# A change to a kernel

A Trainium2 kernel in raw Bass. Each change is traced through the code before it is run; then its result is given, and at the end why.

## The inputs

From the reference program:

~~~python
kernel_name = 'mk_xattn_ffn_d1_seqx_r4_ef2cb3'
~~~

The reference program's inputs, by name, type and shape:

~~~text
x: float32 [16, 256, 512]
fside_S2_0: float32 [256]
ctx_2048: float32 [16, 256, 512]
L0_xattn_k: float32 [32, 512]
L0_ffn_gate_w: float32 [64, 512]
L0_ffn_gate_up_proj: float32 [64, 512, 384]
L0_ffn_down_proj: float32 [64, 192, 512]
L0_ffn_shared_gate_w: float32 [384, 512]
L0_ffn_shared_up_w: float32 [384, 512]
L0_ffn_shared_down_w: float32 [512, 384]
~~~

## The kernel

This version passes the check below. Parts that the changes do not touch are left out, as marked.

~~~python
from contextlib import ExitStack
import numpy as np
import concourse.bass as bass
from concourse import mybir
F32 = mybir.dt.float32
F32R = mybir.dt.float32r
BF16 = mybir.dt.bfloat16
I32 = mybir.dt.int32
U32 = mybir.dt.uint32
ALU = mybir.AluOpType
ACT = mybir.ActivationFunctionType
AX = mybir.AxisListType
P = 128
B, D, L = 16, 256, 512
NH = 8
NT = D // NH
T = B * D
NC = L // P
E, K, CAP = 64, 6, 128
I = 192
SI = 2 * I
IH = I // 2
KVC = B * NH * NH
EPS = 1e-5
FLOOR = -87.3
OTHER, MARK = 1.0, 2.0
NW = 4
NG = 8
NY = 4
NP = 4
def build(nc, x, skip, ctx_in, k, gate_w, gate_up, down, sh_gate, sh_up, sh_down,
          c_sq, c_iota, c_rec, c_table, out):
    xn_rows = nc.dram_tensor("xn_rows", [T + CAP, L], F32, kind="Internal").ap()
    x1_rows = nc.dram_tensor("x1_rows", [T, L], F32, kind="Internal").ap()
    krev = nc.dram_tensor("krev", [NT, L + P], F32, kind="Internal").ap()
    table = nc.dram_tensor("table", [CAP * E, 2], F32, kind="Internal").ap()
    with ExitStack() as stack:
        def sb(name, shape, dt=F32):
            return stack.enter_context(nc.sbuf_tensor(name, shape, dt))
        def ps(name):
            return stack.enter_context(nc.psum_tensor(name, [P, 512], F32))
        def sem(name):
            return stack.enter_context(nc.semaphore(name))
# ... lines 44 to 102 left out
        hid = cT[:].rearrange("p s c n -> p s (c n)")[:, :, 0:SI]
        y = o[:].rearrange("p s c n -> p s (c n)")
        pos = z[:].rearrange("p s (t e) -> p (s t) e", e=E)
        prod = w[:, 0, 0:K * E].rearrange("p (k e) -> p k e", e=E)
        onehot = w[:, 1, 0:K * E].rearrange("p (k e) -> p k e", e=E)
        hT = gr[:, :, 0:2 * P].rearrange("p s (c n) -> p s c n", c=2)
        xg = [buf[:, s, :] for buf in (xt, ct, v, x1) for s in range(2)]
        eo = [y[:, 0, :], y[:, 1, :], w[:, 0, :], w[:, 1, :]]
        Y = [ps(f"Y{n}") for n in range(4)]
        TA, TB, OT, DX = ps("TA"), ps("TB"), ps("OT"), ps("DX")
        DN = [OT, DX]
        k_in, consts_in, small_in = sem("k_in"), sem("consts_in"), sem("small_in")
        gate_w_in, sh_gu_in, sh_down_in = sem("gate_w_in"), sem("sh_gu_in"), sem("sh_down_in")
        dve_setup, krev_ready, krev_out, pads_out = sem("dve_setup"), sem("krev_ready"), sem("krev_out"), sem("pads_out")
        dve_turn, pool_turn = sem("dve_turn"), sem("pool_turn")
        w_ps, w_sb = sem("w_ps"), sem("w_sb")
        tile_in, filter_in = [sem("tile_in0"), sem("tile_in1")], [sem("filter_in0"), sem("filter_in1")]
        ln1_mean, ln1_var, ln1_sd, ln1_rstd = sem("ln1_mean"), sem("ln1_var"), sem("ln1_sd"), sem("ln1_rstd")
        ln1_nb, ln2_nb, toep_lo, kvp_ready, kv_high = sem("ln1_nb"), sem("ln2_nb"), sem("toep_lo"), sem("kvp_ready"), sem("kv_high")
        skip_ready = sem("skip_ready")
        b_xT_lo, b_hT_lo, sh_lo = sem("b_xT_lo"), sem("b_hT_lo"), sem("sh_lo")
        v_ready, w_ready, g_ready = sem("v_ready"), sem("w_ready"), sem("g_ready")
        vT_ps, cT_ps, dx_ps, vT_sb, cT_sb = sem("vT_ps"), sem("cT_ps"), sem("dx_ps"), sem("vT_sb"), sem("cT_sb")
        kv_ready, kv_last, conv_done, z_done, o_done = sem("kv_ready"), sem("kv_last"), sem("conv_done"), sem("z_done"), sem("o_done")
        dc_ready, xr_ready, oT_ps, x1_ready = sem("dc_ready"), sem("xr_ready"), sem("oT_ps"), sem("x1_ready")
        ln2_stats, ln2_mv, ln2_sd, ln2_rstd = sem("ln2_stats"), sem("ln2_mv"), sem("ln2_sd"), sem("ln2_rstd")
        xn_ready, xT_ps, xT_sb, logit_ps = sem("xn_ready"), sem("xT_ps"), sem("xT_sb"), sem("logit_ps")
        x1_out, xn_out = [sem("x1_out0"), sem("x1_out1")], [sem("xn_out0"), sem("xn_out1")]
        max_ready, sc_ready, s8_ready, i8_ready = sem("max_ready"), sem("sc_ready"), sem("s8_ready"), sem("i8_ready")
        sc_kept, idx_ready, s6_ready, b_onehot = sem("sc_kept"), sem("idx_ready"), sem("s6_ready"), sem("b_onehot")
        sc_setup, marked_ready = sem("sc_setup"), sem("marked_ready")
        mask_ready, pre_ready = sem("mask_ready"), sem("pre_ready")
        pos_ps, pos_sb, exp_ready = sem("pos_ps"), sem("pos_sb"), sem("exp_ready")
        sums_ready, rinv_ready, rec_ready = sem("sums_ready"), sem("rinv_ready"), sem("rec_ready")
        prod_ready, pk_ready, slot_ready = sem("prod_ready"), sem("pk_ready"), sem("slot_ready")
        placed = [sem(f"placed{r}") for r in range(NP)]
        b_xn_in, b_x1_in = [sem("b_xn_in0"), sem("b_xn_in1")], [sem("b_x1_in0"), sem("b_x1_in1")]
        b_xT_ps, b_xT_sb, gate_ps, up_ps = sem("b_xT_ps"), sem("b_xT_sb"), sem("gate_ps"), sem("up_ps")
        b_silu, b_hid, b_hT_ps, b_hT_sb, b_down = sem("b_silu"), sem("b_hid"), sem("b_hT_ps"), sem("b_hT_sb"), sem("b_down")
        y_ready, y_out = sem("y_ready"), [sem("y_out0"), sem("y_out1")]
        table_in, idx_i_ready, idx_g_ready, idx_a_ready = sem("table_in"), sem("idx_i_ready"), sem("idx_g_ready"), sem("idx_a_ready")
        weights_in = [sem(f"weights_in{r}") for r in range(NW)]
        gathered = [sem(f"gathered{r}") for r in range(NG)]
        c_xT_ps, c_xT_sb, c_gu, c_silu = sem("c_xT_ps"), sem("c_xT_sb"), sem("c_gu"), sem("c_silu")
        c_hid, c_hT_ps, c_hT_sb, c_down = sem("c_hid"), sem("c_hT_ps"), sem("c_hT_sb"), sem("c_down")
        eo_ready, added = sem("eo_ready"), sem("added")
        def rows(dram, h):
            return dram.rearrange("(b h i) l -> h b i l", b=B, i=NH)[h]
        def landed(n, s, each):
            return (n - s) * (each // 2) + each
        def among(n, *numbers):
            return isinstance(n, int) and n in numbers
        x_f = x.rearrange("b d l -> (b d) l")
        c_f = ctx_in.rearrange("b d l -> (b d) l")
        skip_v = skip.rearrange("(h i) -> h i", i=NH)
        n_up = SI // P
        def weights(sp, e, r):
            sp.dma_start(ring[:, r, 0:NC * SI].rearrange("p (c n) -> p c n", c=NC),
                         gate_up[e].rearrange("(c p) n -> p c n", p=P)).then_inc(weights_in[r], 16)
            sp.dma_start(ring[0:IH, r, NC * SI:].rearrange("p (c n) -> p c n", c=2),
                         down[e].rearrange("(c p) n -> p c n", p=IH)).then_inc(weights_in[r], 16)
        turn_bank = [TB, DX, TB, TB, Y[0], Y[1], TB, Y[2], Y[3], TB, Y[2]]
        n_turn = 2 * NC + n_up
        def shared_part(n):
            if n < 2 * NC:
                c, g = n // 2, n % 2
                return sh_gu[:, :, c, g * SI:(g + 1) * SI], turn_bank[n][:, 0:SI]
            return sh_d[:, :, n - 2 * NC, :], turn_bank[n][:, :]
        block = stack.enter_context(nc.Block())
        @block.sync
        def _(sp):
            def load_rows(h, s):
                sp.dma_start(xt[:, s, :], rows(x_f, h)).then_inc(tile_in[s], 16)
                sp.dma_start(ct[:, s, :], rows(c_f, h)).then_inc(tile_in[s], 16)
            def load_filter(h, s):
                win = krev[h, 0:L]
                sp.dma_start(gr[:, s, :], bass.AP(win.tensor, win.offset, [[1, P], [1, L]])).then_inc(filter_in[s], 16)
                row = skip_v[h]
                sp.dma_start(skip_c[:, s, :], bass.AP(row.tensor, row.offset, [[0, B], [1, NH], [1, 1]])).then_inc(filter_in[s], 16)
            sp.dma_start(kin, k).then_inc(k_in, 16)
            load_rows(0, 0)
            sp.dma_start(sq[:, 0:4, :], c_sq).then_inc(consts_in, 16)
            sp.dma_start(gate_in[:], gate_w).then_inc(gate_w_in, 16)
            sp.wait_ge(dve_setup, 1)
            sp.wait_ge(krev_ready, 1)
            sp.dma_start(krev, kpad[:]).then_inc(krev_out, 16)
            load_rows(1, 1)
            sp.dma_start(iota[:], c_iota).then_inc(small_in, 16)
            sp.wait_ge(krev_out, 16)
            load_filter(0, 0)
            load_filter(1, 1)
            sp.dma_start(rec[:].rearrange("p t k c -> p (t k c)"), c_rec).then_inc(small_in, 16)
            sp.wait_ge(dve_setup, 3)
            sp.dma_start(table, c_table).then_inc(pads_out, 16)
            sp.dma_start(xn_rows[T:T + CAP, :], zeros[:]).then_inc(pads_out, 16)
            sp.dma_start(out[T:T + CAP, :], zeros[:]).then_inc(pads_out, 16)
            sp.dma_start(ring[:, 0, 0:n_up * L].rearrange("p (a l) -> p a l", a=n_up),
                         sh_gate.rearrange("(a p) l -> p a l", p=P)).then_inc(sh_gu_in, 16)
            sp.dma_start(ring[:, 1, 0:n_up * L].rearrange("p (a l) -> p a l", a=n_up),
                         sh_up.rearrange("(a p) l -> p a l", p=P)).then_inc(sh_gu_in, 16)
            sp.dma_start(ring[:, 2, 0:NC * SI].rearrange("p (a i) -> p a i", a=NC),
                         sh_down.rearrange("(a p) i -> p a i", p=P)).then_inc(sh_down_in, 16)
            def store(h, s):
                sp.wait_ge(x1_ready, h + 1)
                sp.dma_start(rows(x1_rows, h), x1[:, s, :]).then_inc(x1_out[s], 16)
                sp.wait_ge(xn_ready, h + 1)
                sp.dma_start(rows(xn_rows[0:T, :], h), xn[:, s, :]).then_inc(xn_out[s], 16)
            def iteration(h, s):
                if not among(h, NT - 3, NT - 2, NT - 1):
                    sp.wait_ge(xr_ready, h + 2)
                    sp.wait_ge(toep_lo, h + 2)
                    load_rows(h + 3, 1 - s)
                    load_filter(h + 3, 1 - s)
                if not among(h, 0):
                    store(h - 1, 1 - s)
            sp.wait_ge(xr_ready, 1)
            sp.wait_ge(toep_lo, 1)
            load_rows(2, 0)
            load_filter(2, 0)
            iteration(0, 0)
            iteration(1, 1)
            iteration(2, 0)
            with sp.Fori(0, 13) as i:
# ... lines 226 to 229 left out
            def b_load_xn(t, s):
                if among(t, 0, 1):
                    sp.wait_ge(xT_ps, NT - 1 + t)
                    sp.wait_ge(xn_out[s], NT // 2 * 16)
                else:
                    sp.wait_ge(b_xT_ps, t - 1)
                sp.dma_start(xn[:, s, :], rows(xn_rows[0:T, :], t)).then_inc(b_xn_in[s], 16)
            def b_load_x1(t, s):
                sp.wait_ge(x1_out[s], landed(t, s, 16))
                sp.dma_start(xr[:, s, :], rows(x1_rows, t)).then_inc(b_x1_in[s], 16)
            def b_store(t, s):
                sp.wait_ge(y_ready, t + 1)
                sp.dma_start(rows(out[0:T, :], t), y[:, s, :]).then_inc(y_out[s], 16)
# ... lines 243 to 247 left out
            def b_iteration(t, s, fetch_xn=True, fetch_x1=True, expert=None):
                if fetch_xn:
                    b_load_xn(t + 2, s)
                if expert is not None:
                    weights(sp, expert, expert)
                if not among(t, 0):
                    b_store(t - 1, 1 - s)
                    if fetch_x1:
                        b_load_x1(t + 1, 1 - s)
            b_iteration(0, 0)
            b_iteration(1, 1)
            sp.wait_ge(sh_lo, n_turn)
            for t in range(2, 2 + NW):
                b_iteration(t, t % 2, expert=t - 2)
# ... lines 262 to 272 left out
        def _(pe):
# ... lines 274 to 278 left out
            def transposes(h, s):
# ... lines 280 to 283 left out
                for c in range(NC):
                    last = pe.transpose(TB[:, c * P:(c + 1) * P], ct[:, s, c * P:(c + 1) * P], ident)
                last.then_inc(cT_ps, 1)
                pe.wait_ge(w_ready, h + 1)
                pe.wait_ge(skip_ready, h + 1)
                pe.matmul(DX[:, :], skip_b[:, s, :], w[:, s, :], start=True, stop=True).then_inc(dx_ps, 1)
            def conv(h, s, c, half):
                u = 2 * c + half
# ... lines 292 to 307 left out
            def turn_o(h, s):
                pe.wait_ge(o_done, h * 8 + 8)
                for c in range(NC):
                    last = pe.transpose(OT[:, c * P:(c + 1) * P], o[:, s, c, :], ident)
                last.then_inc(oT_ps, 1)
            def turn_xn(h, s):
                pe.wait_ge(xn_ready, h + 1)
                for c in range(NC):
                    last = pe.transpose(TA[:, c * P:(c + 1) * P], xn[:, s, c * P:(c + 1) * P], ident)
                last.then_inc(xT_ps, 1)
            def router(h, s):
                pe.wait_ge(xT_sb, h + 1)
                for c in range(NC):
                    last = pe.matmul(DX[:, 0:E], xT[:, s, c, :], gateT[:, c, :], start=(c == 0), stop=(c == NC - 1))
                last.then_inc(logit_ps, 1)
            def turn_weights(n):
                if n == 0:
                    pe.wait_ge(cT_sb, NT)
                elif n == 1:
                    pe.wait_ge(sc_ready, NT - 2)
                    pe.wait_ge(dc_ready, NT)
                elif n in (4, 5):
                    pe.wait_ge(z_done, 8 * (NT - 1) + n + 1)
                elif n in (7, 8):
                    pe.wait_ge(z_done, 8 * (NT - 1) + n)
                else:
                    before = max(m for m in range(n) if turn_bank[m] is turn_bank[n])
                    pe.wait_ge(sh_lo, before + 1)
                if n < 2 * NC:
                    c, g = n // 2, n % 2
                    pe.wait_ge(sh_gu_in, 32)
                    for a in range(n_up):
                        last = pe.transpose(turn_bank[n][:, a * P:(a + 1) * P],
                                            ring[:, g, a * L + c * P:a * L + (c + 1) * P], ident)
                else:
                    a = n - 2 * NC
                    pe.wait_ge(sh_down_in, 16)
                    for c in range(NC):
                        last = pe.transpose(turn_bank[n][:, c * P:(c + 1) * P],
                                            ring[:, 2, c * SI + a * P:c * SI + (a + 1) * P], ident)
                last.then_inc(w_ps, 1)
            def iteration(h, s):
# ... lines 350 to 354 left out
                if among(h, NT - 1):
                    turn_weights(0)
                conv(h, s, 1, 1)
                if among(h, NT - 1):
                    turn_weights(1)
                if not among(h, NT - 1):
                    pe.wait_ge(vT_sb, h + 1)
# ... lines 362 to 368 left out
                if among(h, NT - 1):
                    turn_weights(2)
                if not among(h, 0):
                    if not among(h, NT - 1):
# ... lines 373 to 375 left out
                if among(h, NT - 1):
                    turn_weights(3)
                if not among(h, 0):
                    if not among(h, NT - 1):
                        pe.wait_ge(dc_ready, h + 2)
                    else:
                        pe.wait_ge(sh_lo, 2)
                    router(h - 1, 1 - s)
                conv(h, s, 3, 1)
# ... lines 385 to 387 left out
                iteration(h, h % 2)
            with pe.Fori(0, 13) as i:
                iteration(i * 2 + 3, 1)
                iteration(i * 2 + 4, 0)
            for h in range(NT - 3, NT):
                iteration(h, h % 2)
            def places(g):
                if g == 0:
                    pe.wait_ge(pre_ready, NT)
                    pe.wait_ge(dve_setup, 6)
                    pe.wait_ge(x1_ready, NT)
                    pe.wait_ge(sc_ready, NT)
                elif g >= 2:
                    pe.wait_ge(pos_sb, g - 1)
                t8 = slice(8 * g, 8 * g + 8)
                pe.matmul(DN[g % 2][:, :], sq16[:, 0, :], pre[:, t8, :], start=True, stop=False)
                pe.matmul(DN[g % 2][:, :], sq16[:, 1, :], mask[:, t8, :], start=False, stop=False)
                pe.matmul(DN[g % 2][:, :], sq16[:, 2, :], pre[:, NT:NT + 1, :].to_broadcast([P, 8, E]),
                          start=False, stop=True).then_inc(pos_ps, 1)
            def b_turn(t, s):
                pe.wait_ge(b_xn_in[s], landed(t, s, 16))
                for c in range(NC):
                    last = pe.transpose(TA[:, c * P:(c + 1) * P], xn[:, s, c * P:(c + 1) * P], ident)
                last.then_inc(b_xT_ps, 1)
            def b_half(t, s, g):
                for c in range(NC):
                    for a, b in ((0, 0), (0, 1), (1, 0)):
                        last = pe.matmul(Y[2 * s + g][:, 0:SI], xTs[:, s, a, c, :], sh_gu[:, b, c, g * SI:(g + 1) * SI],
                                         start=(c + a + b == 0), stop=(c == NC - 1 and a == 1))
                last.then_inc(up_ps if g else gate_ps, 1)
            def b_turn_hid(t, s):
                pe.wait_ge(b_hid, t + 1)
                if not among(t, 0):
                    pe.wait_ge(b_hT_lo, t)
                for a in range(n_up):
                    last = pe.transpose(TB[:, a * P:(a + 1) * P], hid[:, s, a * P:(a + 1) * P], ident)
                last.then_inc(b_hT_ps, 1)
            def b_out(t, s):
                pe.wait_ge(b_hT_lo, t + 1)
                for c in range(n_up):
                    for a, b in ((0, 0), (0, 1), (1, 0)):
                        last = pe.matmul(DN[s][:, :], hTs[:, s, a, c, :], sh_d[:, b, c, :],
                                         start=(c + a + b == 0), stop=(c == n_up - 1 and a == 1))
                last.then_inc(b_down, 1)
            def b_iteration(t, s, last=False):
                pe.wait_ge(b_xT_lo, t + 1)
                if not last:
                    b_turn(t + 1, 1 - s)
                pe.wait_ge(b_hid, t - 1)
                b_half(t, s, 0)
                b_turn_hid(t - 1, 1 - s)
                b_half(t, s, 1)
                if among(t, 2):
                    pe.wait_ge(pos_sb, 4)
                else:
                    pe.wait_ge(y_ready, t - 2)
                b_out(t - 1, 1 - s)
            for n in range(4, 7):
                turn_weights(n)
            pe.wait_ge(xT_sb, NT - 1)
            b_turn(0, 0)
            turn_o(NT - 1, 1)
            for n in range(7, n_turn):
                turn_weights(n)
            pe.wait_ge(b_xT_lo, 1)
            pe.wait_ge(sh_lo, 2 * NC)
            b_half(0, 0, 0)
            turn_xn(NT - 1, 1)
            b_half(0, 0, 1)
            pe.wait_ge(sc_ready, NT - 1)
            router(NT - 1, 1)
            b_turn(1, 1)
            places(0)
            places(1)
            pe.wait_ge(b_xT_lo, 2)
            b_turn(2, 0)
            pe.wait_ge(sh_lo, n_turn)
            b_half(1, 1, 0)
            b_turn_hid(0, 0)
            places(2)
            b_half(1, 1, 1)
            places(3)
            pe.wait_ge(pos_sb, 3)
            b_out(0, 0)
            b_iteration(2, 0)
            with pe.Fori(0, 14) as i:
                b_iteration(i * 2 + 3, 1)
                b_iteration(i * 2 + 4, 0)
            b_iteration(NT - 1, 1, last=True)
            b_turn_hid(NT - 1, 1)
            pe.wait_ge(y_ready, NT - 2)
            b_out(NT - 1, 1)
            def c_turn(e, s, g):
                pe.wait_ge(gathered[g], (e - g) * (16 // NG) + 16)
                for c in range(NC):
                    last = pe.transpose(TA[:, c * P:(c + 1) * P], xg[g][:, c * P:(c + 1) * P], ident)
                last.then_inc(c_xT_ps, 1)
            def c_up(e, s, r, part):
                for c in range(2 * part, 2 * part + 2):
                    last = pe.matmul(Y[s][:, 0:SI], xT[:, s, c, :], ring[:, r, c * SI:(c + 1) * SI],
                                     start=(c == 0), stop=(c == NC - 1))
                if part:
                    last.then_inc(c_gu, 1)
            def c_turn_hid(e, s):
                pe.wait_ge(c_hid, e + 1)
                for a in range(2):
                    last = pe.transpose(TB[0:IH, a * P:(a + 1) * P], hid[:, s, a * IH:(a + 1) * IH], ident)
                last.then_inc(c_hT_ps, 1)
            def c_out(e, s, r):
                pe.wait_ge(c_hT_sb, e + 1)
                for a in range(2):
                    o_w = NC * SI + a * L
                    last = pe.matmul(DN[s][:, :], hT[0:IH, s, a, :], ring[0:IH, r, o_w:o_w + L], start=(a == 0), stop=(a == 1))
                last.then_inc(c_down, 1)
            def c_iteration(e, g, first=False, last=False):
                s, r = g % 2, g % NW
                pe.wait_ge(c_xT_sb, e + 1)
                if not last:
                    c_turn(e + 1, 1 - s, (g + 1) % NG)
                pe.wait_ge(weights_in[r], (e - r) * 8 + 32)
                if not (first or among(e, 1)):
                    pe.wait_ge(c_hid, e - 1)
                c_up(e, s, r, 0)
                if not first:
                    c_turn_hid(e - 1, 1 - s)
                c_up(e, s, r, 1)
                if not first:
                    if not among(e, 1, 2):
                        pe.wait_ge(eo_ready, e - 2)
                    c_out(e - 1, 1 - s, (r + NW - 1) % NW)
            pe.wait_ge(b_xT_lo, NT)
            c_turn(0, 0, 0)
            pe.wait_ge(y_ready, NT)
            for e in range(NG):
                c_iteration(e, e, first=(e == 0))
            with pe.Fori(1, E // NG - 1) as i:
                for g in range(NG):
                    c_iteration(i * NG + g, g)
            for e in range(E - NG, E):
                c_iteration(e, e % NG, last=(e == E - 1))
            c_turn_hid(E - 1, 1)
            pe.wait_ge(eo_ready, E - 2)
            c_out(E - 1, 1, NW - 1)
        @block.scalar
        def _(act):
            act.wait_ge(k_in, 16)
            act.activation(kpad[:, 0:L], z[0:NT, 0, ::-1], ACT.Copy).then_inc(krev_ready, 1)
            def minus_mean1(h, s):
                act.wait_ge(tile_in[s], landed(h, s, 32))
                if not among(h, 0):
                    act.wait_ge(ln1_nb, h)
                if not among(h, 0, 1):
                    act.wait_ge(vT_ps, h - 1)
                    act.wait_ge(w_ready, h - 1)
                act.activation(v[:, s, :], xt[:, s, :], ACT.Copy, scale=-1.0 / L, accum_out=mean1[:]).then_inc(ln1_mean, 1)
            def squares1(h, s):
                act.wait_ge(ln1_mean, h + 1)
                act.activation(v[:, s, :], xt[:, s, :], ACT.Square, bias=mean1[:, 0:1], accum_out=var1[:]).then_inc(ln1_var, 1)
            def sqrt1(h):
                act.wait_ge(ln1_var, h + 1)
                if not among(h, 0):
                    act.wait_ge(ln1_rstd, h)
                act.activation(sd1[:], var1[:], ACT.Sqrt, bias=eps[:, 0:1], scale=1.0 / L).then_inc(ln1_sd, 1)
            def apply1(h, s):
                act.wait_ge(ln1_nb, h + 1)
                act.activation(v[:, s, :], xt[:, s, :], ACT.Identity, bias=nb1[:, 0:1], scale=rs1[:, 0:1]).then_inc(v_ready, 1)
            def filter_blocks(h, s):
                act.wait_ge(filter_in[s], landed(h, s, 32))
                if not among(h, 0, 1):
                    act.wait_ge(conv_done, h * 8 - 8)
                act.activation(toep[:, s, 0, :], gr[:, s, ::-1], ACT.Copy).then_inc(g_ready, 1)
                if not among(h, 0, 1):
                    act.wait_ge(dx_ps, h - 1)
                act.activation(skip_b[:, s, :], same_b, ACT.Copy, scale=skip_c[:, s, :]).then_inc(skip_ready, 1)
            def evacuate(h, s):
                act.wait_ge(vT_ps, h + 1)
                if not among(h, 0, 1):
                    act.wait_ge(kvp_ready, h * NC - NC)
                act.activation(vT[:, s, :, :].rearrange("p c n -> p (c n)"), TA[:, :], ACT.Copy).then_inc(vT_sb, 1)
                act.wait_ge(cT_ps, h + 1)
                if not among(h, 0, 1):
                    act.wait_ge(z_done, h * 8 - 8)
                act.activation(cT[:, s, :, :].rearrange("p c n -> p (c n)"), TB[:, :], ACT.Copy).then_inc(cT_sb, 1)
            def kv_high_part(h, s, c):
                act.wait_ge(kvp_ready, h * NC + c + 1)
                if not among(h, 0, 1) and c == 0:
                    act.wait_ge(conv_done, h * 8 - 8)
                act.activation(kv[:, s, 0, c, :], kvp[c], ACT.Copy).then_inc(kv_high, 1)
            def sqrt2(h):
                act.wait_ge(ln2_mv, h + 1)
                act.activation(sd2[:], mv2[:, 1:2], ACT.Sqrt, bias=eps[:, 0:1]).then_inc(ln2_sd, 1)
            def apply2(h, s):
                act.wait_ge(ln2_nb, h + 1)
                if not among(h, 0, 1):
                    act.wait_ge(xn_out[s], landed(h - 2, s, 16))
                act.activation(xn[:, s, :], x1[:, s, :], ACT.Identity, bias=nb2[:, 0:1], scale=rs2[:, 0:1]).then_inc(xn_ready, 1)
            def evacuate_xn(h, s):
                act.wait_ge(xT_ps, h + 1)
                if not among(h, 0, 1):
                    act.wait_ge(logit_ps, h - 1)
                act.activation(xT[:, s, :, :].rearrange("p c n -> p (c n)"), TA[:, :], ACT.Copy).then_inc(xT_sb, 1)
            def keep_scores(h):
                act.wait_ge(sc_ready, h + 1)
                act.activation(sc_all[:, bass.ds(h, 1), :].rearrange("p a e -> p (a e)"), sc[:, 0:E], ACT.Copy).then_inc(sc_kept, 1)
                act.wait_ge(s8_ready, h + 1)
                act.activation(s8_all[:, bass.ds(h, 1), :].rearrange("p a e -> p (a e)"), s8[:], ACT.Copy).then_inc(sc_kept, 1)
            def shared_high(n):
                part, bank = shared_part(n)
                act.wait_ge(w_ps, n + 2)
                if n == 0:
                    act.wait_ge(conv_done, 8 * (NT - 1))
                if n == 2 * NC:
                    act.wait_ge(conv_done, 8 * NT)
                act.activation(part[:, 0, :], bank, ACT.Copy).then_inc(w_sb, 1)
            def iteration(h, s):
# ... lines 603 to 609 left out
                else:
                    shared_high(0)
                if prev:
                    sqrt2(h - 1)
                    apply2(h - 1, 1 - s)
                if not nxt:
                    for n in range(1, 3):
                        shared_high(n)
                if nxt:
                    kv_high_part(h + 1, 1 - s, 0)
                if nxt2:
                    minus_mean1(h + 2, s)
                if nxt:
                    kv_high_part(h + 1, 1 - s, 1)
                if nxt2:
                    squares1(h + 2, s)
                if prev:
                    evacuate_xn(h - 1, 1 - s)
                if nxt2:
                    sqrt1(h + 2)
                if nxt:
                    kv_high_part(h + 1, 1 - s, 2)
                if nxt2:
                    apply1(h + 2, s)
                if nxt:
                    kv_high_part(h + 1, 1 - s, 3)
            act.wait_ge(dve_setup, 3)
            minus_mean1(0, 0)
            squares1(0, 0)
            sqrt1(0)
            apply1(0, 0)
            act.wait_ge(w_ps, 1)
            act.activation(gateT[:].rearrange("p c e -> p (c e)"), Y[0][:, 0:NC * E], ACT.Copy).then_inc(w_sb, 1)
            for h in range(-1, 3):
                iteration(h, h % 2)
            with act.Fori(0, 13) as i:
                iteration(i * 2 + 3, 1)
                iteration(i * 2 + 4, 0)
            for h in range(NT - 3, NT):
                iteration(h, h % 2)
            def b_evacuate(t, s):
                act.wait_ge(b_xT_ps, t + 1)
                if not among(t, 0, 1):
                    act.wait_ge(up_ps, t - 1)
                act.activation(xTs[:, s, 0, :, :].rearrange("p c n -> p (c n)"), TA[:, :], ACT.Copy).then_inc(b_xT_sb, 1)
            def b_gate(t, s):
                act.wait_ge(gate_ps, t + 1)
                if not among(t, 0, 1):
                    act.wait_ge(b_hid, t - 1)
                act.activation(sg[:, s, :], Y[2 * s][:, 0:SI], ACT.Silu).then_inc(b_silu, 1)
            def b_evacuate_hid(t, s):
                act.wait_ge(b_hT_ps, t + 1)
                if not among(t, 0, 1):
                    act.wait_ge(b_down, t - 1)
                act.activation(hTs[:, s, 0, :, :].rearrange("p c n -> p (c n)"), TB[:, 0:SI], ACT.Copy).then_inc(b_hT_sb, 1)
            def b_iteration(t, s):
                if not among(t, NT - 1):
                    b_evacuate(t + 1, 1 - s)
                b_gate(t, s)
                if not among(t, 0):
                    b_evacuate_hid(t - 1, 1 - s)
            def places_out(g):
                act.wait_ge(pos_ps, g + 1)
                act.activation(pos[:, 8 * g:8 * g + 8, :].rearrange("p t e -> p (t e)"), DN[g % 2][:, :], ACT.Copy).then_inc(pos_sb, 1)
            for n in range(3, 7):
                shared_high(n)
            act.wait_ge(conv_done, 8 * NT)
            b_evacuate(0, 0)
            sqrt2(NT - 1)
            apply2(NT - 1, 1)
            keep_scores(NT - 2)
            for n in range(7, n_turn):
                shared_high(n)
            evacuate_xn(NT - 1, 1)
            act.wait_ge(sc_kept, 2 * NT - 2)
            most, last = sc_all[:, 0:NT - 1, :], sc_all[:, NT - 1:NT, :]
            act.activation(most, most, ACT.Exp).then_inc(exp_ready, 1)
            b_evacuate(1, 1)
            keep_scores(NT - 1)
            act.wait_ge(sc_kept, 2 * NT)
            act.activation(last, last, ACT.Exp).then_inc(exp_ready, 1)
            act.activation(s8_all[:].rearrange("p t e -> p (t e)"), s8_all[:].rearrange("p t e -> p (t e)"), ACT.Exp).then_inc(exp_ready, 1)
            act.wait_ge(o_done, 8 * NT)
            places_out(0)
            b_gate(0, 0)
            places_out(1)
            b_evacuate(2, 0)
            b_evacuate_hid(0, 0)
            places_out(2)
            b_gate(1, 1)
            places_out(3)
            b_iteration(2, 0)
            with act.Fori(0, 14) as i:
                b_iteration(i * 2 + 3, 1)
                b_iteration(i * 2 + 4, 0)
            b_iteration(NT - 1, 1)
            b_evacuate_hid(NT - 1, 1)
            def c_evacuate(e, s, first=False):
                act.wait_ge(c_xT_ps, e + 1)
                if first:
                    act.wait_ge(up_ps, NT)
                else:
                    act.wait_ge(c_gu, e - 1)
                act.activation(xT[:, s, :, :].rearrange("p c n -> p (c n)"), TA[:, :], ACT.Copy).then_inc(c_xT_sb, 1)
            def c_gate(e, s):
                act.wait_ge(c_gu, e + 1)
                if among(e, 0):
                    act.wait_ge(b_hid, NT)
                elif not among(e, 1):
                    act.wait_ge(c_hid, e - 1)
                act.activation(sg[:, s, 0:I], Y[s][:, 0:I], ACT.Silu).then_inc(c_silu, 1)
            def c_evacuate_hid(e, s):
                act.wait_ge(c_hT_ps, e + 1)
                if among(e, 0):
                    act.wait_ge(b_down, NT)
                elif not among(e, 1):
                    act.wait_ge(c_down, e - 1)
                act.activation(hT[0:IH, s, 0:2, :].rearrange("p c n -> p (c n)"), TB[0:IH, 0:2 * P], ACT.Copy).then_inc(c_hT_sb, 1)
            def c_iteration(e, s, last=False):
                if not last:
                    c_evacuate(e + 1, 1 - s, first=(among(e, 0)))
                if not among(e, 0):
                    c_evacuate_hid(e - 1, 1 - s)
                c_gate(e, s)
            c_evacuate(0, 0, first=True)
            for e in range(3):
                c_iteration(e, e % 2)
            with act.Fori(0, (E - 4) // 2) as i:
                c_iteration(i * 2 + 3, 1)
                c_iteration(i * 2 + 4, 0)
            c_iteration(E - 1, 1, last=True)
            c_evacuate_hid(E - 1, 1)
        @block.gpsimd
        def _(pool):
            def product(h, s, c):
                if c == 0:
                    pool.wait_ge(vT_sb, h + 1)
                    pool.wait_ge(cT_sb, h + 1)
                if c < NC - 1 and not among(h, 0):
                    pool.wait_ge(kv_ready, (h - 1) * (NC - 1) + c + 1)
                elif not among(h, 0):
                    pool.wait_ge(kv_last, h)
                a = vT[:, s, c, :].rearrange("p (b i) -> p b i", i=NH).unsqueeze(3).to_broadcast([P, B, NH, NH])
                d = cT[:, s, c, :].rearrange("p (b j) -> p b j", j=NH).unsqueeze(2).to_broadcast([P, B, NH, NH])
                pool.tensor_tensor(kvp[c].rearrange("p (b i j) -> p b i j", i=NH, j=NH), a, d,
                                   ALU.mult).then_inc(kvp_ready, 1)
            def low_part(h, s, c):
                pool.wait_ge(kvp_ready, h * NC + c + 1)
                pool.wait_ge(kv_high, h * NC + c + 1)
                if not among(h, 0, 1) and c == 0:
                    pool.wait_ge(conv_done, h * 8 - 8)
                pool.tensor_tensor(kv[:, s, 1, c, :], kvp[c], kv[:, s, 0, c, :].bitcast(F32),
                                   ALU.subtract).then_inc(kv_ready, 1)
            def v_ctx(h, s):
                pool.wait_ge(v_ready, h + 1)
                if not among(h, 0, 1):
                    pool.wait_ge(xr_ready, h - 1)
                pool.tensor_tensor(w[:, s, :], v[:, s, :], ct[:, s, :], ALU.mult).then_inc(w_ready, 1)
# ... lines 768 to 785 left out
            def scatter(t, r):
                pool.wait_ge(slot_ready, t * 2 + 2)
                pool.sem_inc(pool_turn, 1)
                for c in range(K):
                    pool.indirect_dma_start(
                        out=table, out_offset=bass.IndirectOffsetOnAxis(ap=slot[:, r, c:c + 1], axis=0),
                        in_=recs[:, r, c, :], in_offset=None, bounds_check=CAP * E - 1, oob_is_err=False,
                    ).then_inc(placed[r], 16)
# ... lines 794 to 796 left out
            def fetch(e, r):
                pool.tensor_copy(idx_g[:, r:r + 1], idx_i[:, bass.ds(e, 1)]).then_inc(idx_g_ready, 1)
                pool.wait_ge(idx_g_ready, e + 1)
                if not among(e, *range(NG)):
                    pool.wait_ge(c_xT_ps, e - NG + 1)
                pool.sem_inc(pool_turn, 1)
                pool.indirect_dma_start(out=xg[r], out_offset=None, in_=xn_rows,
                                        in_offset=bass.IndirectOffsetOnAxis(ap=idx_g[:, r:r + 1], axis=0),
                                        ).then_inc(gathered[r], 16)
# ... lines 806 to 840 left out
        def _(dve):
# ... lines 842 to 849 left out
            def rstd1(h):
                dve.wait_ge(ln1_sd, h + 1)
                if not among(h, 0):
                    dve.wait_ge(v_ready, h)
                dve.reciprocal(rs1[:], sd1[:]).then_inc(ln1_rstd, 1)
            def shift1(h):
                dve.wait_ge(ln1_rstd, h + 1)
                dve.tensor_scalar(nb1[:], mean1[:, 0:1], rs1[:, 0:1], None, ALU.mult).then_inc(ln1_nb, 1)
            def stats2(h, s):
                dve.wait_ge(x1_ready, h + 1)
                dve.bn_stats(st2[:], x1[:, s, :]).then_inc(ln2_stats, 1)
            def mean2(h):
                dve.wait_ge(ln2_stats, h + 1)
                if not among(h, 0):
                    dve.wait_ge(xn_ready, h)
                dve.sem_inc(dve_turn, 1)
                dve.bn_aggr(mv2[:], st2[:]).then_inc(ln2_mv, 1)
            def rstd2(h):
                dve.wait_ge(ln2_sd, h + 1)
                dve.reciprocal(rs2[:], sd2[:]).then_inc(ln2_rstd, 1)
            def shift2(h):
                dve.wait_ge(ln2_rstd, h + 1)
                dve.tensor_scalar(nb2[:], mv2[:, 0:1], rs2[:, 0:1], -1.0, ALU.mult, ALU.mult).then_inc(ln2_nb, 1)
            def filter_low(h, s):
                dve.wait_ge(g_ready, h + 1)
                dve.tensor_tensor(toep[:, s, 1, :], gr[:, s, ::-1], toep[:, s, 0, :].bitcast(F32), ALU.subtract).then_inc(toep_lo, 1)
            def times(h, s, u):
                dve.wait_ge(conv_done, h * 8 + u + 1)
                if not (among(h, 0) and u < 4):
                    dve.wait_ge(o_done, h * 8 + u - 3)
                m = cT[:, s, u // 2, u % 2 * 64:(u % 2 + 1) * 64].unsqueeze(2).to_broadcast([P, 64, NH])
                dve.tensor_tensor(z[:, u % 4, :].rearrange("p (n j) -> p n j", j=NH),
                                  Y[u % 4][:, :].rearrange("p (n j) -> p n j", j=NH), m, ALU.mult).then_inc(z_done, 1)
            def total(h, s, u):
                dve.wait_ge(z_done, h * 8 + u + 1)
                dve.tensor_reduce(o[:, s, u // 2, u % 2 * 64:(u % 2 + 1) * 64].rearrange("p (b j) -> p b j", j=NH),
                                  z[:, u % 4, :].rearrange("p (b i j) -> p b j i", i=NH, j=NH), AX.X, ALU.add).then_inc(o_done, 1)
            def last_low_part(h, s):
                c = NC - 1
                dve.wait_ge(kv_high, h * NC + c + 1)
                if not among(h, 0, 1):
                    dve.wait_ge(conv_done, h * 8 - 8)
                dve.tensor_tensor(kv[:, s, 1, c, :], kvp[c], kv[:, s, 0, c, :].bitcast(F32),
                                  ALU.subtract).then_inc(kv_last, 1)
            def skip_term(h, s):
                dve.wait_ge(dx_ps, h + 1)
                dve.tensor_tensor(w[:, s, :], DX[:, :], ct[:, s, :], ALU.mult).then_inc(dc_ready, 1)
            def residual(h, s):
                dve.wait_ge(dc_ready, h + 1)
                if not among(h, 0, 1):
                    dve.wait_ge(x1_ready, h - 1)
                dve.tensor_tensor(xr[:, s, :], w[:, s, :], xt[:, s, :], ALU.add).then_inc(xr_ready, 1)
            def add_x1(h, s):
                dve.wait_ge(oT_ps, h + 1)
                dve.wait_ge(xr_ready, h + 1)
                if not among(h, 0, 1):
                    dve.wait_ge(x1_out[s], landed(h - 2, s, 16))
                dve.tensor_tensor(x1[:, s, :], OT[:, :], xr[:, s, :], ALU.add).then_inc(x1_ready, 1)
            def best_logit(h):
                dve.wait_ge(logit_ps, h + 1)
                dve.sem_inc(dve_turn, 1)
                dve.max(m8[:], DX[:, 0:E]).then_inc(max_ready, 1)
            def scores(h):
                dve.wait_ge(max_ready, h + 1)
                if not among(h, 0):
                    dve.wait_ge(sc_kept, h * 2)
                dve.tensor_scalar(sc[:, 0:E], DX[:, 0:E], m8[:, 0:1], FLOOR, ALU.subtract, ALU.max).then_inc(sc_ready, 1)
            def best_scores(h):
                dve.wait_ge(sc_ready, h + 1)
                dve.sem_inc(dve_turn, 1)
                dve.max(s8[:], sc[:, 0:E]).then_inc(s8_ready, 1)
            def best_experts(h):
                dve.wait_ge(s8_ready, h + 1)
                dve.sem_inc(dve_turn, 1)
                dve.max_index(i8[:], s8[:], sc[:, 0:E]).then_inc(i8_ready, 1)
            def experts_kept(h):
                dve.wait_ge(i8_ready, h + 1)
                idx = idx_all[:, bass.ds(h, 1), :].rearrange("p a k -> p (a k)")
                dve.tensor_copy(idx, i8[:, 0:K]).then_inc(idx_ready, 1)
            def six_scores(h):
                dve.wait_ge(s8_ready, h + 1)
                dve.tensor_copy(s6[:, 0:K], s8[:, 0:K]).then_inc(s6_ready, 1)
            def experts_marked(h):
                dve.wait_ge(s6_ready, h + 1)
                dve.sem_inc(dve_turn, 1)
                dve.match_replace(marked[:], s6[:], sc[:], MARK).then_inc(marked_ready, 1)
            def experts_mask(h):
                dve.wait_ge(marked_ready, h + 1)
                mk = mask[:, bass.ds(h, 1), :].rearrange("p a e -> p (a e)")
                dve.tensor_scalar(mk, marked[:, 0:E], MARK, None, ALU.is_equal).then_inc(mask_ready, 1)
            def experts_counted(h):
                dve.wait_ge(mask_ready, h + 1)
                dve.tensor_tensor(pre[:, bass.ds(h + 1, 1), :], pre[:, bass.ds(h, 1), :], mask[:, bass.ds(h, 1), :],
                                  ALU.add).then_inc(pre_ready, 1)
            def shared_low(n):
                part, bank = shared_part(n)
                dve.wait_ge(w_sb, n + 2)
                dve.tensor_tensor(part[:, 1, :], bank, part[:, 0, :].bitcast(F32), ALU.subtract).then_inc(sh_lo, 1)
            def iteration(h, s):
                prev, prev2 = not among(h, 0), not among(h, 0, 1)
# ... lines 950 to 986 left out
                if not nxt:
                    shared_low(0)
                total(h, s, 3)
                if prev2:
# ... lines 991 to 993 left out
                else:
                    shared_low(1)
                times(h, s, 4)
                if prev2:
# ... lines 998 to 1002 left out
                if not nxt:
                    shared_low(2)
                total(h, s, 5)
                if nxt2:
# ... lines 1007 to 1011 left out
                if not nxt:
                    shared_low(3)
                total(h, s, 6)
            for h in range(2):
# ... lines 1016 to 1025 left out
            with dve.Fori(0, 13) as i:
                iteration(i * 2 + 3, 1)
                iteration(i * 2 + 4, 0)
            for h in range(NT - 3, NT):
                iteration(h, h % 2)
            def place_onehot(t):
                idx = idx_all[:, bass.ds(t, 1), :].rearrange("p a k -> p (a k)")
                dve.tensor_tensor(onehot, iota[:].unsqueeze(1).to_broadcast([P, K, E]), idx.unsqueeze(2).to_broadcast([P, K, E]),
                                  ALU.is_equal).then_inc(b_onehot, 1)
            def place_product(t):
                dve.wait_ge(b_onehot, t + 1)
                dve.tensor_tensor(prod, onehot,
                                  pos[:, bass.ds(t, 1), :].to_broadcast([P, K, E]), ALU.mult).then_inc(prod_ready, 1)
            def place_sum(t):
                dve.wait_ge(prod_ready, t + 1)
                dve.tensor_reduce(pk[:], prod, AX.X, ALU.add).then_inc(pk_ready, 1)
            def place_records(t, r):
                dve.wait_ge(pk_ready, t + 1)
                if not among(t, *range(NP)):
                    dve.wait_ge(placed[r], (t - r) * (K * 16 // NP))
                dve.scalar_tensor_tensor(slot[:, r, :], pk[:], float(E), idx_all[:, bass.ds(t, 1), :].rearrange("p a k -> p (a k)"),
                                         ALU.mult, ALU.add).then_inc(slot_ready, 1)
                dve.tensor_copy(recs[:, r, :, :].rearrange("p k c -> p (k c)"),
                                rec[:, bass.ds(t, 1), :, :].rearrange("p a k c -> p (a k c)")).then_inc(slot_ready, 1)
            def place(t, r):
                place_onehot(t)
                place_product(t)
                place_sum(t)
                place_records(t, r)
            def b_rows_low(t, s):
                dve.wait_ge(b_xT_sb, t + 1)
                dve.tensor_tensor(xTs[:, s, 1, :, :].rearrange("p c n -> p (c n)"), TA[:, :],
                                  xTs[:, s, 0, :, :].rearrange("p c n -> p (c n)").bitcast(F32), ALU.subtract).then_inc(b_xT_lo, 1)
            def b_hidden_low(t, s):
                dve.wait_ge(b_hT_sb, t + 1)
                dve.tensor_tensor(hTs[:, s, 1, :, :].rearrange("p c n -> p (c n)"), TB[:, 0:SI],
                                  hTs[:, s, 0, :, :].rearrange("p c n -> p (c n)").bitcast(F32), ALU.subtract).then_inc(b_hT_lo, 1)
            def b_hidden(t, s):
                dve.wait_ge(b_silu, t + 1)
                dve.wait_ge(up_ps, t + 1)
                if not among(t, 0, 1):
                    dve.wait_ge(b_hT_ps, t - 1)
                dve.tensor_tensor(hid[:, s, :], Y[2 * s + 1][:, 0:SI], sg[:, s, :], ALU.mult).then_inc(b_hid, 1)
            def b_result(t, s):
                dve.wait_ge(b_down, t + 1)
                dve.wait_ge(b_x1_in[s], landed(t, s, 16))
                if not among(t, 0, 1):
                    dve.wait_ge(y_out[s], landed(t - 2, s, 16))
                dve.tensor_tensor(y[:, s, :], DN[s][:, :], xr[:, s, :], ALU.add).then_inc(y_ready, 1)
            times(NT - 1, 1, 7)
            best_logit(NT - 2)
            total(NT - 1, 1, 7)
            scores(NT - 2)
            for n in range(4, 7):
                shared_low(n)
            b_rows_low(0, 0)
            add_x1(NT - 1, 1)
            best_scores(NT - 2)
            stats2(NT - 1, 1)
            best_experts(NT - 2)
            mean2(NT - 1)
            experts_kept(NT - 2)
            rstd2(NT - 1)
            six_scores(NT - 2)
            shift2(NT - 1)
            shared_low(7)
            experts_marked(NT - 2)
            shared_low(8)
            experts_mask(NT - 2)
            shared_low(9)
            experts_counted(NT - 2)
            shared_low(10)
            best_logit(NT - 1)
            scores(NT - 1)
            best_scores(NT - 1)
            best_experts(NT - 1)
            experts_kept(NT - 1)
            six_scores(NT - 1)
            experts_marked(NT - 1)
            experts_mask(NT - 1)
            experts_counted(NT - 1)
            b_rows_low(1, 1)
            dve.wait_ge(exp_ready, 3)
            dve.tensor_reduce(sums[:], sc_all[:], AX.X, ALU.add).then_inc(sums_ready, 1)
            dve.wait_ge(sums_ready, 1)
            dve.reciprocal(rinv[:], sums[:]).then_inc(rinv_ready, 1)
            place_onehot(0)
            dve.wait_ge(rinv_ready, 1)
            dve.tensor_tensor(rec[:, :, :, 1], s8_all[:, :, 0:K], rinv[:].unsqueeze(2).to_broadcast([P, NT, K]),
                              ALU.mult).then_inc(rec_ready, 1)
            dve.wait_ge(pos_sb, 1)
            place_product(0)
            b_hidden(0, 0)
            place_sum(0)
            dve.wait_ge(rec_ready, 1)
            place_records(0, 0)
            b_rows_low(2, 0)
            place_onehot(1)
            b_hidden_low(0, 0)
            place_product(1)
            b_hidden(1, 1)
            place_sum(1)
            b_result(0, 0)
            place_records(1, 1)
            dve.wait_ge(pos_sb, 4)
            def b_iteration(t, s, r, ahead=2):
                n = t + ahead
                to_place = not among(t, NT - 2, NT - 1)
                if not among(t, NT - 1):
                    b_rows_low(t + 1, 1 - s)
                if to_place:
                    place_onehot(n)
                b_hidden_low(t - 1, 1 - s)
                if to_place:
                    place_product(n)
                b_hidden(t, s)
                if to_place:
                    place_sum(n)
                b_result(t - 1, 1 - s)
                if to_place:
                    place_records(n, r)
            b_iteration(2, 0, 2, ahead=0)
            place(3, 3)
            b_iteration(3, 1, 0, ahead=1)
            place(5, 1)
            with dve.Fori(1, NT // NP - 1) as i:
                for r in range(NP):
                    b_iteration(i * NP + r, r % 2, (r + 2) % NP)
            for t in range(NT - NP, NT):
                b_iteration(t, t % 2, (t + 2) % NP)
            b_hidden_low(NT - 1, 1)
            b_result(NT - 1, 1)
            dve.wait_ge(table_in, 16)
            def c_hidden(e, s):
                dve.wait_ge(c_silu, e + 1)
                if among(e, 0):
                    dve.wait_ge(b_hT_ps, NT)
                elif not among(e, 1):
                    dve.wait_ge(c_hT_ps, e - 1)
                dve.tensor_tensor(hid[:, s, 0:I], Y[s][:, I:2 * I], sg[:, s, 0:I], ALU.mult).then_inc(c_hid, 1)
            def c_result(e, r):
                s = r % 2
                dve.wait_ge(c_down, e + 1)
                if among(e, 0, 1):
                    dve.wait_ge(y_out[s], NT // 2 * 16)
                elif not among(e, *range(NY)):
                    dve.wait_ge(added, (e - NY + 1) * 16)
                dve.tensor_scalar(eo[r], DN[s][:, :], tbl[:, bass.ds(e, 1), 1], None, ALU.mult).then_inc(eo_ready, 1)
            def c_iteration(e, r):
                c_hidden(e, r % 2)
                if not among(e, 0):
                    c_result(e - 1, (r - 1) % NY)
            for e in range(2 * NY):
                c_iteration(e, e % NY)
            with dve.Fori(2, E // NY) as i:
                for r in range(NY):
                    c_iteration(i * NY + r, r)
            c_result(E - 1, (E - 1) % NY)
_INS = ['x', 'fside_S2_0', 'ctx_2048', 'L0_xattn_k', 'L0_ffn_gate_w', 'L0_ffn_gate_up_proj', 'L0_ffn_down_proj',
        'L0_ffn_shared_gate_w', 'L0_ffn_shared_up_w', 'L0_ffn_shared_down_w']
def constants():
# ... lines 1187 to 1190 left out
    iota = np.tile(np.arange(E, dtype=np.float32), (P, 1))
# ... lines 1192 to 1196 left out
def kernel(**inputs):
# ... lines 1198 to 1204 left out
    for name, value in data:
        a = _np.ascontiguousarray(value)
        arrays[f"in_{name}_dram"] = a
        args.append(nc.dram_tensor(f"in_{name}_dram", a.shape, _mybir.dt.from_np(a.dtype), kind="ExternalInput").ap())
    args.append(nc.dram_tensor("out_0_dram", (T + CAP, L), _mybir.dt.float32, kind="ExternalOutput").ap())
# ... lines 1210 to 1213 left out
~~~

## The check

Each version is built for the chip and then run in the instruction-level simulator with its race detector on. The run must end, and the outputs must be finite and agree with the reference within bounds. A version can fail by a data race, a semaphore race, a deadlock, NaN or inf, wrong values, a read of memory that it has not written, or a refusal by the build. The simulator fills memory that was never written with NaN and refuses most reads of bytes that still belong to an earlier tile.

## Change 1, to the kernel above

~~~diff
--- before.py
+++ after.py
@@ -446,9 +446,9 @@
                 turn_weights(n)
             pe.wait_ge(xT_sb, NT - 1)
             b_turn(0, 0)
+            turn_weights(7)
             turn_o(NT - 1, 1)
-            for n in range(7, n_turn):
-                turn_weights(n)
+            turn_weights(8)
             pe.wait_ge(b_xT_lo, 1)
             pe.wait_ge(sh_lo, 2 * NC)
             b_half(0, 0, 0)
@@ -457,17 +457,19 @@
             pe.wait_ge(sc_ready, NT - 1)
             router(NT - 1, 1)
             b_turn(1, 1)
+            turn_weights(9)
+            turn_weights(10)
             places(0)
             places(1)
             pe.wait_ge(b_xT_lo, 2)
             b_turn(2, 0)
-            pe.wait_ge(sh_lo, n_turn)
             b_half(1, 1, 0)
             b_turn_hid(0, 0)
             places(2)
             b_half(1, 1, 1)
             places(3)
             pe.wait_ge(pos_sb, 3)
+            pe.wait_ge(sh_lo, n_turn)
             b_out(0, 0)
             b_iteration(2, 0)
             with pe.Fori(0, 14) as i:
@@ -675,22 +677,24 @@
                 shared_high(n)
             act.wait_ge(conv_done, 8 * NT)
             b_evacuate(0, 0)
+            shared_high(7)
             sqrt2(NT - 1)
             apply2(NT - 1, 1)
             keep_scores(NT - 2)
-            for n in range(7, n_turn):
-                shared_high(n)
+            shared_high(8)
             evacuate_xn(NT - 1, 1)
             act.wait_ge(sc_kept, 2 * NT - 2)
             most, last = sc_all[:, 0:NT - 1, :], sc_all[:, NT - 1:NT, :]
             act.activation(most, most, ACT.Exp).then_inc(exp_ready, 1)
             b_evacuate(1, 1)
+            shared_high(9)
             keep_scores(NT - 1)
             act.wait_ge(sc_kept, 2 * NT)
             act.activation(last, last, ACT.Exp).then_inc(exp_ready, 1)
             act.activation(s8_all[:].rearrange("p t e -> p (t e)"), s8_all[:].rearrange("p t e -> p (t e)"), ACT.Exp).then_inc(exp_ready, 1)
             act.wait_ge(o_done, 8 * NT)
             places_out(0)
+            shared_high(10)
             b_gate(0, 0)
             places_out(1)
             b_evacuate(2, 0)
@@ -1084,17 +1088,15 @@
             stats2(NT - 1, 1)
             best_experts(NT - 2)
             mean2(NT - 1)
+            shared_low(7)
             experts_kept(NT - 2)
             rstd2(NT - 1)
             six_scores(NT - 2)
             shift2(NT - 1)
-            shared_low(7)
             experts_marked(NT - 2)
             shared_low(8)
             experts_mask(NT - 2)
-            shared_low(9)
             experts_counted(NT - 2)
-            shared_low(10)
             best_logit(NT - 1)
             scores(NT - 1)
             best_scores(NT - 1)
@@ -1105,6 +1107,7 @@
             experts_mask(NT - 1)
             experts_counted(NT - 1)
             b_rows_low(1, 1)
+            shared_low(9)
             dve.wait_ge(exp_ready, 3)
             dve.tensor_reduce(sums[:], sc_all[:], AX.X, ALU.add).then_inc(sums_ready, 1)
             dve.wait_ge(sums_ready, 1)
@@ -1119,6 +1122,7 @@
             place_sum(0)
             dve.wait_ge(rec_ready, 1)
             place_records(0, 0)
+            shared_low(10)
             b_rows_low(2, 0)
             place_onehot(1)
             b_hidden_low(0, 0)
~~~

### Trace

1. Hunks in order.
 - PE, first hunk: `turn_weights(7)` (bank Y[2]) moves ahead of `turn_o(NT - 1, 1)`, and `turn_weights(8)` (Y[3]) follows it.
 - PE, second hunk: `turn_weights(9)` (TB) and `turn_weights(10)` (Y[2]) go after `b_turn(1, 1)`. `pe.wait_ge(sh_lo, n_turn)` moves from before `b_half(1, 1, 0)` to before `b_out(0, 0)`.
 - ACT: `shared_high(7)`, `(8)`, `(9)`, `(10)` spread out; 10 comes after `places_out(0)`.
 - DVE: `shared_low(7)` goes after `mean2(NT - 1)`, 9 after `b_rows_low(1, 1)`, 10 after `place_records(0, 0)`.

2. Counts. NT = 32, NC = 4, n_up = 3, n_turn = 11. `w_ps` and `w_sb` carry one extra from the gate weights, so part n needs `w_ps` and `w_sb` at n + 2, and `sh_lo` reaches n + 1. Each engine still handles 7, 8, 9, 10 in ascending order, so every count keeps its meaning.

3. Do parts 7 and 8 deadlock? Turn 7 waits `z_done` 8·31+7 = 255, turn 8 waits 256; DVE's `times(31, 1, 7)` opens its tail and meets 256. ACT's `shared_high(7)` needs `w_ps` 9, given before `turn_o`. DVE needs `oT_ps` 32 for `add_x1`, and PE issues `turn_o` without needing `sh_lo` 8. DVE then does `shared_low(7)` with `w_sb` 9 and PE passes `pe.wait_ge(sh_lo, 2 * NC)`. For part 8, ACT first runs `keep_scores(NT - 2)`, needing `s8_ready` 31, which DVE gives before `stats2`. Closed: no cycle.

4. Do parts 9 and 10 deadlock? Turn 9 has before = 6, wait `sh_lo` 7; turn 10 has before = 7, wait `sh_lo` 8. Both are already met. `shared_high(9)` needs `w_ps` 11, given right after `b_turn(1, 1)`. `shared_high(10)` needs `w_ps` 12 and follows `places_out(0)`, which needs `pos_ps` 1 from `places(0)`. PE reaches that with `pre_ready` 32, `x1_ready` 32 and `sc_ready` 32, all given before `shared_low(9)`. DVE's `place_product(0)` needs `pos_sb` 1, and `b_hidden(0, 0)` needs `b_silu` 1, after `shared_high(10)`. `shared_low(10)` then has `w_sb` 12. No cycle.

5. TB: is part 9 read before `b_turn_hid(0, 0)` overwrites it? That function does `pe.wait_ge(b_hid, t + 1)`, so `b_hid` 1. `b_hidden(0, 0)` sits behind `shared_low(9)` on DVE, whose queue is strict FIFO by the Trainium skill's PSUM page, and `shared_low(9)` itself waited for `w_sb` 11. TB is closed through `b_hid`.

6. Y[2]: is part 10 read before its next writer? The writer is `b_half(1, 1, 0)`, into `Y[2 * s + g]` with s = 1, g = 0: Y[2], columns 0 to 383, start=True. Part 10 has a = 2 and `turn_bank[n][:, :]` with four transposes, columns 0 to 511 of the same bank. Readers are ACT `shared_high(10)` and DVE `shared_low(10)`.
 PE waits between turn 10 and that matmul:
 - `places(0)`: `pre_ready` 32, `dve_setup` 6, `x1_ready` 32, `sc_ready` 32, all signalled by DVE before `shared_low(9)`.
 - `places(1)`: none, since g = 1 takes neither branch.
 - `pe.wait_ge(b_xT_lo, 2)`: from `b_rows_low(1, 1)`, again before `shared_low(9)`.
 - `b_turn(2, 0)`: `b_xn_in[0]` at landed(2, 0, 16) = 32. SP's load waited only `b_xT_ps` 1, and its earlier gates precede part 10.
 - `b_half` contains no wait.
 None implies `w_sb` 12 or `sh_lo` 11. The old `pe.wait_ge(sh_lo, n_turn)` supplied both; it now stands after `b_half(1, 1, 0)`.

7. Could timing hide this? ACT starts `shared_high(10)` only after `places_out(0)`, which itself begins when `places(0)` finishes; DVE's read comes later still, after `b_hidden(0, 0)`, `place_sum(0)` and `place_records(0, 0)`. PE meanwhile has only three matmuls and four transposes before writing Y[2]. The overwrite very likely precedes the DVE read. The PSUM page also makes simultaneous access to one bank × quadrant by two engines a collision. Both reads are unordered against the write.

8. Remaining places. Y[3], part 8: next writer is `b_half(1, 1, 1)`, after `b_turn_hid(0, 0)` and thus `b_hid` 1, which follows `shared_low(8)`. Closed. `sh_d` use: `b_out(0, 0)` is behind `sh_lo` 11. Ring slots: SP keeps `sp.wait_ge(sh_lo, n_turn)` before expert weights. The layout of `sh_d` is in left-out lines; the verdict does not need it.

9. Weighing: no deadlock, and TB and Y[3] are ordered. The one certain fault is Y[2], where PE's `b_half(1, 1, 0)` has no order against `shared_high(10)` or `shared_low(10)`. Wrong shared down weights would follow, but the race detector should meet the unordered pair first. Forecast: a data race on Y[2].

Verdict before the run: it fails with a data race (chance of passing: 3 in 100).

### Result

The version failed with a data race.

~~~text
PsumBankConflict: PSUM bank conflict (core 0): Activation READ(Y2) and the earlier PE WRITE(Y2) both use PSUM bank 2, partitions 0-31, and nothing orders them: the earlier instruction is PE instruction #2686 and engine Activation is only synchronized with PE instructions through #2667.
Prior Instruction I-1419 :  PE Matmult out=[dt.float32@Y2_set:[[512, 128], [1, 384]]] in=[dt.float32r@split_set+2304:[[16384, 128], [1, 384]], dt.float32r@split_set+11136:[[16384, 128], [1, 128]]] start_tensor_calc=False stop_tensor_calc=True tile_size=(128, 128) tile_position=(0, 0)  update:S[gate_ps]++1
Current Instruction I-2643 : ACT Activation wait:S[w_ps]>=12 out=[dt.float32r@split_set+7168:[[16384, 128], [1, 512]]] in=[dt.float32@Y2_set:[[512, 128], [1, 512]], 0, 1, 0] func=ActivationFunctionType.Copy  update:S[w_sb]++1
~~~

## Trying a fix

Step 6 found this fault: ACT's read, waiting for `w_ps` 12, is `shared_high(10)`, and PE #2686, which updates `gate_ps`, is `b_half(1, 1, 0)`. The moved `sh_lo` wait must again precede that matmul: one count of 11 covers both ACT's and DVE's reads of Y[2].

~~~diff
--- before.py
+++ after.py
@@ -464,4 +464,5 @@
             pe.wait_ge(b_xT_lo, 2)
             b_turn(2, 0)
+            pe.wait_ge(sh_lo, n_turn)
             b_half(1, 1, 0)
             b_turn_hid(0, 0)
@@ -470,5 +471,4 @@
             places(3)
             pe.wait_ge(pos_sb, 3)
-            pe.wait_ge(sh_lo, n_turn)
             b_out(0, 0)
             b_iteration(2, 0)
~~~

`shared_low(10)` follows `w_sb` 12, so `sh_lo` 11 orders both reads before the overwrite and still precedes `b_out(0, 0)`. The new risk is a deadlock. DVE needs `pos_sb` 1, `b_silu` 1 and `up_ps` 1 before part 10; PE has already issued `places(0)` and both halves of tile 0, so none depends on the waiting matmul. The spread-out turns remain. Only aliases in left-out lines leave modest doubt. Chance of passing: 93 in 100.

The patched version passed the check.

The run confirms that the `sh_lo` 11 wait before `b_half(1, 1, 0)` cures the fault without a deadlock; the patched version was not run on a chip. The patch takes back one part of the change: `b_half(1, 1, 0)`, `b_turn_hid(0, 0)`, `places(2)`, `b_half(1, 1, 1)` and `places(3)` may no longer run before `shared_low(10)` ends.

## Why change 1 failed

The Trainium skill's PSUM page gives the rule: two engines' accesses to one bank and quadrant need an order, reads included. On a chip (not run) the accesses can collide, or part 10's weights can be overwritten before being split, so harm is real.

The trace in hindsight. The forecast was right, by the right cause. Steps 6 and 7 decided it: step 6 lists the PE waits between turn 10 and `b_half(1, 1, 0)`, and the message shows that ACT's read too came after the overwrite, an order that step 7 had called very likely only for DVE's read. Step 8 set aside the left-out layout of `sh_d`, on which nothing rested. The failing run settles the Y[2] ordering for ACT; it does not name the DVE read, and it stopped before the wrong weights of step 9 could show. The patched version passed, so the check finds no second fault in it. The restored wait also stands before the next writers of TB and Y[3], so this pass does not test the orders through `b_hid` of steps 5 and 8 by themselves. The finding of steps 3 and 4 that the spread-out turns close without a cycle is borne out with the wait back in its place.

To carry over. When a wait is moved past matmuls, list each bank those matmuls overwrite and find, for every earlier reader on the other engines, the wait that still orders it. A wait placed for the weights may also have been guarding the bank they were turned in.
